# A change to a kernel

A Trainium2 kernel in raw Bass. Each change is traced through the code before it is run; then its result is given, and at the end why.

## The inputs

The reference program's inputs, by name, type and shape:

~~~text
x: float32 [8, 512, 256]
ctx_1024: float32 [8, 512, 256]
L0_attn_Wk: float32 [128, 256]
L0_attn_bk: float32 [128]
L0_attn_Wv: float32 [128, 256]
L0_attn_bv: float32 [128]
L0_attn_Wq: float32 [128, 256]
L0_attn_bq: float32 [128]
L0_attn_Wo: float32 [256, 128]
L0_attn_bo: float32 [256]
L0_xattn_w_q: float32 [256, 256]
L0_xattn_b_q: float32 [256]
L0_xattn_w_k: float32 [256, 256]
L0_xattn_b_k: float32 [256]
L0_xattn_w_v: float32 [256, 256]
L0_xattn_b_v: float32 [256]
L0_xattn_w_o: float32 [256, 256]
L0_xattn_b_o: float32 [256]
L0_ffn_W_qkv: float32 [256, 768]
L0_ffn_b_qkv: float32 [768]
L0_ffn_W_gate: float32 [256, 8]
L0_ffn_b_gate: float32 [8]
L0_ffn_W_experts: float32 [8, 256, 256]
L0_ffn_b_experts: float32 [8, 256]
~~~

## The kernel

This version passes the check below. Parts that the changes do not touch are left out, as marked.

~~~python
from contextlib import ExitStack
import concourse.bass as bass
from concourse import mybir
F32 = mybir.dt.float32
I32 = mybir.dt.int32
F32R = mybir.dt.float32r
ALU = mybir.AluOpType
ACT = mybir.ActivationFunctionType
AX_X = mybir.AxisListType.X
P = 128
B, T, D = 8, 512, 256
DC = D // P
TB = T // P
MEM = 128
H, HD = 16, 16
G, HG = 4, 4
E = 8
TERMS = 3
ROWS = TERMS * HD
VW = HD + 4
SHIFT = 2
SIDES = 2
PAIRS = H // SIDES
HALF = PAIRS // DC
RING = 3
Q_PART = (0, 0, 1)
K_PART = (0, 1, 0)
GATE_W = P // TB
LATE_COLS = D - HG * HD
EPS = 1e-5
DECAY, RATE = 0.99, 0.01
A_AT = [0, 512, 896, 1152]
PHASES = [("C", 0)] + [ph for n in range(B - 1) for ph in (("C", n + 1), ("S", n))] + [("S", B - 1)]
PHASE = {ph: p for p, ph in enumerate(PHASES)}
SLOTS = G * TB
MAX_LEAD = 6
GROUPS = G * len(PHASES)
LIN_FIRST = {"q1": (-23, 0), "k1": (-23, 1), "v1": (-22, 0), "s0": (-22, 1), "s1": (-21, 0), "s23": (-21, 1),
             "o1": (-20, 0), "y01": (-19, 0), "y23": (-19, 1), "kc0": (-18, 0), "cv0": (-18, 0), "x0": (-17, 1),
             "x1": (-16, 0), "qc0": (-15, 0), "cv1": (-15, 1), "kc1": (-14, 1), "qc1": (-7, 1),
             "stats01": (-19, 1), "stats23": (-18, 0), "aggr": (-18, 0), "root": (-18, 0), "apply01": (-18, 1),
             "apply23": (-18, 1),
             "x_bias": (-21, 0), "x1_bias": (-17, 0), "load_xT": (-21, 1), "load_x": (-12, 0), "load_ctx": (-12, 0)}
LIN_SECOND = {"q1": (-13, 1), "k1": (-6, 1), "v1": (-14, 0), "s0": (-5, 1), "s1": (-4, 1), "s23": (-3, 1),
              "o1": (-2, 1), "y01": (-1, 1), "y23": (0, 1), "kc0": (2, 1), "x0": (4, 0), "x1": (5, 0), "qc0": (6, 1),
              "cv0": (3, 1), "cv1": (4, 1), "kc1": (8, 1), "qc1": (10, 1),
              "stats01": (0, 0), "stats23": (1, 0), "aggr": (1, 0), "root": (1, 1), "apply01": (2, 0), "apply23": (2, 1),
              "x_bias": (-4, 0), "x1_bias": (20, 1), "load_xT": (-4, 0), "load_x": (3, 0), "load_ctx": (12, 0)}
LIN_THIRD = {"q1": (-37, 1), "k1": (-36, 1), "v1": (-41, 1), "s0": (-35, 1), "s1": (-34, 1), "s23": (-33, 1),
# ... lines 50 to 52 left out
LIN = {"q1": (-36, 1), "k1": (-33, 1), "v1": (-32, 1), "s0": (-27, 0), "s1": (-25, 0), "s23": (-24, 0),
# ... lines 54 to 56 left out
       "apply23": (-17, 0),
       "x_bias": (-27, 0), "x1_bias": (7, 0), "load_xT": (-31, 0), "load_x": (-17, 1), "load_ctx": (-1, 0)}
MID_LONG = {"hT0": (20, 0), "hT1": (20, 1), "cy0": (21, 1), "cy1": (22, 1), "x2T0": (27, 0), "x2T1": (28, 0),
            "gate": (29, 0), "gateT": (31, 0), "combT": (33, 1), "be0": (36, 0), "be1": (37, 0), "k3c0": (34, 0), "q3c0": (35, 1),
            "v3a": (38, 0), "v3b": (39, 1), "k3c1": (42, 0), "q3c1": (43, 1),
            "stats01": (22, 1), "stats23": (23, 1), "aggr": (24, 0), "root": (24, 1), "apply01": (25, 1),
            "apply23": (26, 0), "g_exp": (32, 0), "choose": (32, 1), "choose_end": (33, 0)}
MID_SHORT = {"hT0": (17, 0), "hT1": (17, 0), "cy0": (17, 0), "cy1": (17, 1), "x2T0": (19, 0), "x2T1": (19, 0),
# ... lines 65 to 68 left out
LAST = {"sum": (3, 0), "stats01": (4, 0), "stats23": (4, 1), "aggr": (5, 0), "root": (5, 1), "apply01": (7, 0),
        "apply23": (8, 0), "out": (9, 0)}
END = {**LAST, "sum": (-1, 0), "stats01": (-1, 1), "stats23": (1, 0), "aggr": (1, 1)}
MOE_LONG = [(33, 1), (35, 0)] + [(s, 1) for s in (36, 37, 40, 44, 45, 46, 47, 48, 49, 52)] + \
           [(53, 0), (55, 0), (56, 0), (57, 1)]
MOE_FIRST = [(24, 1), (25, 1), (28, 0), (29, 1), (30, 1), (31, 0), (31, 1), (32, 1), (33, 0), (33, 1), (35, 1), (36, 1), (37, 0),
             (39, 0), (40, 0), (41, 0)]
MOE_LAST_BUT_ONE = [(33, 1), (35, 0)] + [(s, 1) for s in (36, 37, 39, 40, 41)] + [(43, 0), (44, 0)] + \
                   [(s, 1) for s in (44, 45, 46, 47, 48)] + [(50, 0), (50, 1)]
MOE_LAST = [(24, 1), (25, 1), (28, 1)] + [(s, 1) for s in range(31, 44)]
MOE_ENTRIES = TB * E // 2 + 2
UNITS_LIN = ("q1", "k1", "v1", "s0", "s1", "s23", "o1", "y01", "y23", "x0", "x1", "kc0", "qc0", "cv0", "cv1", "kc1", "qc1")
UNITS_MID = ("hT0", "hT1", "cy0", "cy1", "x2T0", "x2T1", "k3c0", "q3c0", "gate", "gateT", "k3c1", "q3c1", "v3a", "v3b",
             "combT", "be0", "be1")
FIRST_HALF, LAST_HALF = 2 * -23, 2 * (SLOTS * len(PHASES) + 10)
def start_of(kind, n):
    return SLOTS * PHASE[kind, n]
def lin_table(n):
    return LIN_FIRST if n == 0 else LIN_SECOND if n == 1 else {**LIN, **LIN_THIRD} if n == 2 else LIN
def lin_at(task, n):
    slot, half = lin_table(n)[task]
    return 2 * (slot + (start_of("C", n) if n >= 2 else 0)) + half
def mid_at(task, n):
    slot, half = (MID_SHORT if n in (0, B - 1) else MID_LONG)[task]
    return 2 * (slot + start_of("C", n)) + half
def last_at(task, n):
    slot, half = (END if n == B - 1 else LAST)[task]
    return 2 * (slot + start_of("S", n) + SLOTS) + half
def moe_at(n, k):
    table = MOE_FIRST if n == 0 else MOE_LAST if n == B - 1 else MOE_LAST_BUT_ONE if n == B - 2 else MOE_LONG
    slot, half = table[k]
    return 2 * (slot + start_of("C", n)) + half
def wanted(g):
    return g in (G * PHASE["C", 0] + G - 1, G * PHASE["C", B - 1] + G - 1, GROUPS - 1)
def soon(task, n):
    return task in ("hT0", "hT1", "x2T0", "x2T1") and n in (0, B - 1)
def first_out(task, n):
    return soon(task, n) or task in ("k3c0", "q3c0") and n in (0, B - 1)
def quick(k, n):
    return k == 0 and n == 0 or k == 1 and n in (0, B - 1)
def heads_slot(g):
    return 4 * g + (4 if wanted(g) else 6)
def plan_units():
    halves = {t: [] for t in range(FIRST_HALF, LAST_HALF + 1)}
# ... lines 113 to 129 left out
UNITS = plan_units()
ORDER = [unit for t in sorted(UNITS) for unit in UNITS[t]]
PLACE = {unit: u for u, unit in enumerate(ORDER)}
NORM = ("stats01", "stats23", "aggr", "apply23")
EARLY_OUT = ("s0", "s1", "s23", "v1", "y01", "y23", "cv0", "cv1", "cy0", "cy1", "v3a", "v3b", "shift", "gateT")
SPLITS = ("kc0", "kc1", "qc0", "qc1", "k3c0", "k3c1", "q3c0", "q3c1")
def own_signal(task):
    return task in SPLITS or task in ("be0", "be1", "shift", "heads", "gateT", "x2T0", "x2T1") or task.startswith("moe")
TAKEN = {unit: sum(not own_signal(ORDER[v][0]) for v in range(u % 2, u + 1, 2)) for u, unit in enumerate(ORDER)}
ENTRY = {}
# ... lines 140 to 142 left out
def plan_others():
    halves = {e: {t: [] for t in range(FIRST_HALF, LAST_HALF + 1)} for e in ("dve", "pool", "act", "sp")}
    for n in range(B):
        halves["pool"][lin_at("root", n)].append(("root", 0, n))
        halves["pool"][mid_at("root", n)].append(("root", 1, n))
        halves["pool"][last_at("root", n)].append(("root", 2, n))
        for task in ("sum", "apply01", "apply23"):
            halves["pool" if n + 1 < B else "dve"][last_at(task, n)].append((task, 2, n))
        for task in ("apply01", "apply23"):
            halves["dve" if task == "apply23" and quick(0, n) else "act"][lin_at(task, n)].append((task, 0, n))
            halves["dve" if task == "apply23" and quick(1, n) else "act"][mid_at(task, n)].append((task, 1, n))
        for task in ("stats01", "stats23", "aggr"):
            halves["dve"][lin_at(task, n)].append((task, 0, n))
            halves["dve"][mid_at(task, n)].append((task, 1, n))
            halves["dve"][last_at(task, n)].append((task, 2, n))
        for task in ("choose", "choose_end"):
            halves["dve"][mid_at(task, n)].append((task, 1, n))
        halves["act"][mid_at("g_exp", n)].append(("g_exp", 1, n))
        halves["pool"][lin_at("x_bias", n)].append(("x_bias", 0, n))
        halves["pool"][lin_at("x1_bias", n)].append(("x1_bias", 1, n))
        if n + 1 < B:
            for task in ("load_xT", "load_x", "load_ctx"):
                halves["sp"][lin_at(task, n)].append((task, n + 1))
        halves["sp"][last_at("out", n)].append(("out", n))
        for c in range(DC):
            for layer, at, names in (("C", lin_at, ("kc", "qc")), ("S", mid_at, ("k3c", "q3c"))):
                for kind, name in zip("kq", names):
                    halves["sp"][at(f"{name}{c}", n) + 1].append(("stack_" + kind, 2 * PHASE[layer, n] + c))
    for (task, n), k in ENTRY.items():
        t = mid_at(task, n) if task in ("be0", "be1") else moe_at(n, int(task[3:]))
        halves["pool"][t + 1].append((task, 1, n))
    for g in range(GROUPS):
        halves["act"][2 * (4 * g + 4) + 1].append(("oT", g, None))
        halves["sp"][2 * (4 * g - 2) + 1].insert(0, ("shift", g))
    return halves
OTHERS = plan_others()
FIRST = ("wq1", "wk1", "bq1", "bk1")
EARLY = ("wv1", "bv1", "decay", "wo1", "bo1", "ident")
STAGED = ("we", "wqkv3")
def head_tile(i):
    g, n = i // (HG * TB), i % (HG * TB)
    return g, n // (TB * SIDES), n // SIDES % TB, n % SIDES
def decoder(nc, x, xT, ctxT, w, out):
    with ExitStack() as ctx:
        def sb(name, shape, dt=F32):
            return ctx.enter_context(nc.sbuf_tensor(name, shape, dt))
        def sem(name):
            return ctx.enter_context(nc.semaphore(name))
        W = {name: sb("w_" + name, list(ap.shape)) for name, ap in w.items() if name not in STAGED}
        ident = W["ident"]
# ... lines 193 to 201 left out
        v1 = lin[:, 1280:1280 + TB * MEM].rearrange("p (n m) -> p n m", n=TB)
        headsT = lin[:, 0:DC * T].rearrange("p (c t) -> p c t", c=DC)
        o1T = sb("o1T", [P, T])
        combT = o1T[0:E, :]
        gateT = sb("gateT", [P, P])[:]
        x1 = sb("x1", [P, TB, D])
        x1b = sb("x1b", [P, TB, D])
        x2 = sb("x2", [P, 2, TB, D])
        x2T_part = (sb("x2T_hi", [P, DC, T]), sb("x2T_lo", [P, DC, T]))
        part = {n: sb(n + "_parts", [P, 2, T]) for n in "qk"}
        qs = sb("qs", [P, RING, HALF, T])
        ks = sb("ks", [P, RING, HALF, T])
        v2 = [sb(f"v2_{n}", [P, TB, H * VW + 32 - VW]) for n in range(2)]
        probs = sb("probs", [P, 3, SIDES, T])
        oT = sb("oT", [P, T])
# ... lines 217 to 231 left out
        g_e = sb("g_e", [P, TB, E])
        g_s = sb("g_s", [P, 2, TB])
        g_p = sb("g_p", [P, TB, E])
        above = sb("above", [P, TB, E, E])
        tied = sb("tied", [P, TB, E, E])
        rank = sb("rank", [P, TB, E])
        comb = sb("comb", [P, TB, E])
        moe = sb("moe", [P, 2, 512])
        we_part = (sb("we_hi", [P, DC, E * D]), sb("we_lo", [P, DC, E * D]))
        w3_part = (sb("w3_hi", [P, DC, 3 * D]), sb("w3_lo", [P, DC, 3 * D]))
        w3_stage = (heads[:].rearrange("p n d -> p (n d)").rearrange("p (c d) -> p c d", c=DC),
                    moe[:, 0, :].rearrange("p (c d) -> p c d", c=DC))
# ... lines 244 to 246 left out
        sc = ctx.enter_context(nc.psum_tensor("sc", [P, SIDES, 512], F32))
        mx = ctx.enter_context(nc.psum_tensor("mx", [P, 3, 512], F32))
        ms = ctx.enter_context(nc.psum_tensor("ms", [P, 2, 512], F32))
        op = ctx.enter_context(nc.psum_tensor("op", [P, 512], F32))
        w_first, w_in, w_late, we_in = sem("w_first"), sem("w_in"), sem("w_late"), sem("we_in")
        scaled, we_cut, w3_in, w3_cut, fills = sem("scaled"), sem("we_cut"), sem("w3_in"), sem("w3_cut"), sem("fills")
        x_in, xT_in, ctx_in, y_out = sem("x_in"), sem("xT_in"), sem("ctx_in"), sem("y_out")
        stack_in = {"k": sem("stack_k_in"), "q": sem("stack_q_in")}
        shift_in = [sem(f"shift_in{n}") for n in range(2)]
        ms_t = [sem(f"ms_t{n}") for n in range(2)]
        ms_out = [sem(f"ms_out{n}") for n in range(2)]
        max_t, max_out = sem("max_t"), sem("max_out")
        score, exp_out, pv, oT_out = sem("score"), sem("exp_out"), sem("pv"), sem("oT_out")
        part_high = {"k": sem("k_high"), "q": sem("q_high")}
        part_low = {"k": sem("k_low"), "q": sem("q_low")}
# ... lines 262 to 267 left out
        g_step, g_exp = sem("g_step"), sem("g_exp")
        moe_out, acc = sem("moe_out"), sem("acc")
        LN_STEPS = (12, 12, 10)
        G_STEPS = 12
        LATE = tuple(n for n in w if n not in FIRST + EARLY + STAGED)
        block = ctx.enter_context(nc.Block())
        def unit_bank(unit):
            return ms[:, PLACE[unit] % 2, :]
        def wait_unit(eng, *unit):
            eng.wait_ge(ms_t[PLACE[unit] % 2], PLACE[unit] // 2 + 1)
        def wait_unit_out(eng, task, n):
            if task in SPLITS:
                eng.wait_ge(part_low[task[0]], half_stack(task, n) + 1)
            elif task in ("be0", "be1") or task.startswith("moe"):
                eng.wait_ge(moe_out, 2 * ENTRY[task, n] + 2)
            elif task == "shift":
                eng.wait_ge(shift_out, n + 1)
            elif task == "heads":
                eng.wait_ge(heads_out, n + 1)
            elif task == "gateT":
                eng.wait_ge(g_step, G_STEPS * n + 1)
            elif task in ("x2T0", "x2T1"):
                eng.wait_ge(x2_low, DC * n + int(task[3]) + 1)
            else:
                eng.wait_ge(ms_out[PLACE[task, n] % 2], TAKEN[task, n])
        def half_stack(task, n):
            return 2 * PHASE["S" if "3" in task else "C", n] + int(task[-1])
        def stack_of(g):
            return 2 * (g // G) + g % G // 2
        @block.sync
        def _(sp):
            def load(name, n):
                if name == "load_xT":
                    if n >= 1:
                        wait_unit(sp, "k1", n - 1)
                        wait_unit(sp, "v1", n - 1)
                    sp.dma_start(xT_s[:], xT[n:n + 1].rearrange("o (c p) t -> p (o c) t", p=P)).then_inc(xT_in, 16)
                elif name == "load_x":
                    if n >= 1:
                        sp.wait_ge(ln_out[0], TB * n)
                    sp.dma_start(x_s[:], x[n:n + 1].rearrange("o (n p) d -> p (o n) d", p=P)).then_inc(x_in, 16)
                else:
                    if n >= 1:
                        wait_unit(sp, "kc1", n - 1)
                        wait_unit(sp, "cv1", n - 1)
                    sp.dma_start(ctxT_s[:], ctxT[n:n + 1].rearrange("o (c p) t -> p (o c) t", p=P)).then_inc(ctx_in, 16)
            def stack(name, e):
                dst, which = (ks, K_PART) if name == "k" else (qs, Q_PART)
                sp.wait_ge(part_low[name], e + 1)
                if e == 0:
                    sp.wait_ge(fills, 5)
                if e >= RING:
                    sp.wait_ge(score, 2 * 8 * (e - RING + 1))
                    sp.wait_ge(max_t, 32 * (e - RING + 1))
                for side in range(SIDES if (name, e) != ("q", 0) else 1):
                    for r in range(TERMS):
                        at = 64 * side + HD * r
                        sp.dma_start(dst[at:at + HD, e % RING, :, :],
                                     part[name][64 * side:64 * side + 64, which[r], :]).then_inc(stack_in[name], 16)
            def shift(g):
                sp.wait_ge(shift_out, g + 1)
                wide = HG // SIDES
                first = wide * (g % 2)
                for side in range(SIDES):
                    at = 64 * side + ROWS
                    rows = SHIFT * wide * TB
                    sp.dma_start(qs[at:at + SHIFT, stack_of(g) % RING, first:first + wide, :]
                                 .rearrange("a h (n t) -> a (h n) t", n=TB),
                                 shift_r[rows * side:rows * side + rows, g % 2, :]).then_inc(shift_in[g % 2], 16)
            def output(n):
                if n + 1 < B:
                    sp.wait_ge(ln_out[2], TB * (n + 1))
                    sp.dma_start(out[n:n + 1].rearrange("o (n p) d -> p (o n) d", p=P), x2[:, n % 2, :, :]).then_inc(y_out, 16)
                else:
                    for h in range(2):
                        sp.wait_ge(ln_out[2], TB * n + 2 * h + 2)
                        sp.dma_start(out[n:n + 1, 2 * h * P:2 * h * P + 2 * P].rearrange("o (n p) d -> p (o n) d", p=P),
                                     x2[:, n % 2, 2 * h:2 * h + 2, :]).then_inc(y_out, 16)
# ... lines 346 to 353 left out
            for k in range(2):
                sp.dma_start(w3_stage[k], w["wqkv3"][:, :, W3_COLS[k]]).then_inc(w3_in, 16)
            for c in range(DC):
                sp.dma_start(we_stage[c], w["we"][:, c, :]).then_inc(we_in, 16)
            for t in range(FIRST_HALF, LAST_HALF + 1):
                for task, n in OTHERS["sp"][t]:
                    if task == "shift":
                        shift(n)
# ... lines 362 to 369 left out
        def _(pe):
            def mm(dst, lhsT, rhs, first, last):
                return nc.tensor.matmul(dst, lhsT, rhs, start=first, stop=last, skip_group_check=True)
            def busy(times, wide, bank=op):
                a, b = (oT[:, 0:P], oT[:, 0:wide]) if bank is op else (ident[:], W["decay"][:, 0:wide])
                for _ in range(times):
                    mm(bank[:, 0:wide], a, b, True, True)
            def project(dst, wt, src, cols):
                for c in range(DC):
                    last = mm(dst, wt[:, c, cols], src[:, c, :], c == 0, c == DC - 1)
                return last
# ... lines 381 to 410 left out
            def unit(task, n):
# ... lines 412 to 481 left out
                elif task in ("v3a", "v3b"):
# ... lines 483 to 485 left out
                    if n == 0:
                        pe.wait_ge(w3_cut, 4)
                    last = project_part_rows(bank, D, x2T_part, w3_part, slice(2 * D, 3 * D), (2 * h, 2 * h + 1))
                elif task == "gate":
# ... lines 490 to 492 left out
                elif task == "gateT":
                    wait_unit_out(pe, "gate", n)
                    last = nc.tensor.transpose(bank[:, 0:P], gateT, ident[:])
                elif task == "combT":
                    pe.wait_ge(g_step, G_STEPS * (n + 1))
                    for t in range(TB):
                        last = nc.tensor.transpose(bank[0:E, t * P:t * P + P], comb[:, t, :], ident[:])
                elif task in ("be0", "be1"):
                    wait_unit_out(pe, "combT", n)
                    for j in range(2):
                        t = 2 * int(task[2]) + j
                        last = mm(bank[:, j * D:j * D + D], combT[:, t * P:t * P + P], W["be"][:], True, True)
                else:
                    k = int(task[3:])
                    t, pair = k // (E // 2), k % (E // 2)
# ... lines 508 to 515 left out
                last.then_inc(ms_t[u % 2], 1)
            def max_tiles(i):
                g, pair, t, _ = head_tile(i)
                e = stack_of(g)
                if i % 32 == 0:
                    for name in "kq":
                        pe.wait_ge(stack_in[name], 16 * TERMS * SIDES * (e + 1))
                if i >= 2:
                    pe.wait_ge(max_out, i - 1)
                for side in range(SIDES):
                    at = 64 * side
                    mm(mx[:, (i + side) % 3, :], qs[at:at + ROWS, e % RING, 2 * (g % 2) + pair, t * P:t * P + P].bitcast(F32R),
                       ks[at:at + ROWS, e % RING, 2 * (g % 2) + pair, :].bitcast(F32R), True, True).then_inc(max_t, 1)
            def scores(s, h):
                g, kb = s // TB, s % TB
                e = stack_of(g)
                if 2 * s + h >= 1:
                    pe.wait_ge(exp_out, 2 * s + h)
                if kb == 0 and h == 0:
                    pe.wait_ge(shift_in[g % 2], 16 * SIDES * (g // 2 + 1))
                for side in range(SIDES):
                    at = 64 * side
                    last = mm(sc[:, side, :],
                              ks[at:at + ROWS + SHIFT, e % RING, 2 * (g % 2) + h, kb * P:kb * P + P].bitcast(F32R),
                              qs[at:at + ROWS + SHIFT, e % RING, 2 * (g % 2) + h, :].bitcast(F32R), True, True)
                last.then_inc(score, 1)
            def values(s):
                g, kb = s // TB, s % TB
                p = g // G
                pe.wait_ge(exp_out, 2 * s + 2)
                if s % SLOTS == 0:
                    layer, n = PHASES[p]
                    for name in ("cv0", "cv1") if layer == "C" else ("v3a", "v3b"):
                        wait_unit_out(pe, name, n)
                if kb == 0 and g >= 1:
                    pe.wait_ge(oT_out, g)
                for j in range(HG):
                    at = (HG * (g % G) + j) * VW
                    last = mm(op[32 * j:32 * j + 32, :], v2[p % 2][:, kb, at:at + 32],
                              probs[:, (2 * s + j // 2) % 3, j % 2, :], kb == 0, kb == TB - 1)
                last.then_inc(pv, 1)
# ... lines 557 to 590 left out
        def _(act):
            def copy(dst, src, bias=None):
                if bias is None:
                    return nc.scalar.activation(dst, src, ACT.Copy)
                return nc.scalar.activation(dst, src, ACT.Identity, bias=bias, scale=1.0)
            def high(task, n):
                name, c = task[0], int(task[-1])
                e = half_stack(task, n)
                bias = {"kc": W["bk2"], "qc": bq2, "k3": W["bk3"], "q3": bq3}[task[0:2]]
                if e >= 1:
                    act.wait_ge(stack_in[name], 16 * TERMS * SIDES * e)
                wait_unit(act, task, n)
                copy(part[name][:, 0, :].bitcast(F32R), unit_bank((task, n)), bias[:, c:c + 1]).then_inc(part_high[name], 1)
            def take_out(task, n):
                bank = unit_bank((task, n))
                done = ms_out[PLACE[task, n] % 2]
                if task in ("q1", "k1"):
                    if n >= 1:
                        wait_unit(act, "qc1", n - 1)
                    wait_unit(act, task, n)
                    copy(q1T if task == "q1" else k1T, bank, W["b" + task][:, 0:1]).then_inc(done, 1)
                elif task == "o1":
                    wait_unit(act, task, n)
                    copy(o1T[:], bank).then_inc(done, 1)
                elif task in ("x0", "x1"):
                    wait_unit(act, task, n)
                    copy(x1T[:, int(task[1]), :], bank).then_inc(done, 1)
                elif task in ("hT0", "hT1"):
                    wait_unit(act, task, n)
                    copy(headsT[:, int(task[2]), :], bank).then_inc(done, 1)
                elif task in ("x2T0", "x2T1"):
                    wait_unit(act, task, n)
                    copy(x2T_part[0][:, int(task[3]), :].bitcast(F32R), bank).then_inc(x2_high, 1)
                elif task == "gate":
                    wait_unit(act, task, n)
                    copy(gateT, bank[:, 0:P]).then_inc(done, 1)
                elif task == "combT":
                    wait_unit(act, task, n)
                    copy(combT, bank[0:E, :]).then_inc(done, 1)
                elif task in ("be0", "be1"):
                    k = ENTRY[task, n]
                    wait_unit(act, task, n)
                    if k >= 2:
                        act.wait_ge(acc, 2 * (k - 1))
                    copy(moe[:, k % 2, :], bank).then_inc(moe_out, 2)
                elif task.startswith("moe"):
                    k = ENTRY[task, n]
                    t, pair = int(task[3:]) // (E // 2), int(task[3:]) % (E // 2)
                    wait_unit(act, task, n)
                    act.wait_ge(g_step, G_STEPS * (n + 1))
                    if k >= 2:
                        act.wait_ge(acc, 2 * (k - 1))
                    for j in range(2):
                        e = 2 * pair + j
                        nc.scalar.activation(moe[:, k % 2, j * D:j * D + D], bank[:, j * D:j * D + D], ACT.Copy,
                                             scale=comb[:, t, e:e + 1]).then_inc(moe_out, 1)
            def exps(s, h):
                act.wait_ge(score, 2 * s + h + 1)
                if s - 1 + h >= 1:
                    act.wait_ge(pv, s - 1 + h)
                nc.scalar.activation(probs[:, (2 * s + h) % 3, :, :], sc[:], ACT.Exp).then_inc(exp_out, 1)
# ... lines 652 to 678 left out
            for t in range(FIRST_HALF, LAST_HALF + 1):
# ... lines 680 to 707 left out
                if t == lin_at("qc0", 0) + 1:
                    act.wait_ge(part_low["q"], 1)
                    for i in range(TERMS):
                        act.dma_start(qs[64 + HD * i:64 + HD * i + HD, 0, :, :],
                                      part["q"][64:128, Q_PART[i], :]).then_inc(stack_in["q"], 16)
                if t == lin_at("kc1", 0) + 1:
                    act.wait_ge(we_in, 16 * DC)
                    for c in range(DC):
                        copy(we_part[0][:, c, :].bitcast(F32R), we_stage[c]).then_inc(we_cut, 1)
                    for k in range(2):
                        copy(w3_part[0][:, :, W3_COLS[k]].bitcast(F32R), w3_stage[k]).then_inc(w3_cut, 1)
        @block.vector
        def _(dve):
            def low(task, n):
# ... lines 722 to 725 left out
                nc.vector.scalar_tensor_tensor(out=part[name][:, 1, :].bitcast(F32R), in0=unit_bank((task, n)),
                                               scalar=bias[:, c:c + 1], in1=part[name][:, 0, :], op0=ALU.add,
                                               op1=ALU.subtract).then_inc(part_low[name], 1)
            def values_in(dst, task, n, h, bias):
                return nc.vector.tensor_tensor(
# ... lines 731 to 877 left out
            def choose(n):
                def g_wait(k):
                    dve.wait_ge(g_step, G_STEPS * n + k)
                wide = [P, TB, E]
                dve.wait_ge(g_exp, n + 1)
                nc.vector.tensor_reduce(g_s[:, 0, :], g_e[:], AX_X, ALU.add).then_inc(g_step, 1)
                g_wait(4)
                nc.vector.reciprocal(g_s[:, 1, :], g_s[:, 0, :]).then_inc(g_step, 1)
                g_wait(5)
                nc.vector.tensor_tensor(g_p[:], g_e[:],
                                        g_s[:, 1, :].rearrange("p (n o) -> p n o", o=1).broadcast_to(wide),
                                        ALU.mult).then_inc(g_step, 1)
                g_wait(6)
                mine = g_p[:].rearrange("p n (e o) -> p n e o", o=1).broadcast_to([P, TB, E, E])
                theirs = g_p[:].rearrange("p n (o e) -> p n o e", o=1).broadcast_to([P, TB, E, E])
                nc.vector.tensor_tensor(above[:], theirs, mine, ALU.is_gt).then_inc(g_step, 1)
                nc.vector.tensor_tensor(tied[:], theirs, mine, ALU.is_equal).then_inc(g_step, 1)
            def choose_end(n):
                def g_wait(k):
                    dve.wait_ge(g_step, G_STEPS * n + k)
                g_wait(8)
                earlier = W["earlier"][:].rearrange("p (o m) -> p o m", o=1).broadcast_to([P, TB, E * E])
                nc.vector.tensor_tensor(tied[:].rearrange("p n e m -> p n (e m)"),
                                        tied[:].rearrange("p n e m -> p n (e m)"), earlier, ALU.mult) \
                    .then_inc(g_step, 1)
                g_wait(9)
                nc.vector.tensor_tensor(above[:], above[:], tied[:], ALU.add).then_inc(g_step, 1)
                g_wait(10)
                nc.vector.tensor_reduce(rank[:], above[:], AX_X, ALU.add).then_inc(g_step, 1)
                g_wait(11)
                if n >= 1:
                    dve.wait_ge(moe_out, 2 * MOE_ENTRIES * n)
                nc.vector.scalar_tensor_tensor(out=comb[:], in0=rank[:], scalar=2.0, in1=g_p[:],
                                               op0=ALU.is_lt, op1=ALU.mult).then_inc(g_step, 1)
            nc.vector.memset(oT[:], 0.0).then_inc(zeros, 1)
            dve.wait_ge(w_in, 16 * len(EARLY))
            for t in range(FIRST_HALF, LAST_HALF + 1):
                s, h = t // 2, t % 2
                if t == lin_at("kc0", 0) + 1:
                    dve.wait_ge(w_late, 16 * len(LATE))
                    dve.wait_ge(fills, 5)
                if t == 2 * G:
                    dve.wait_ge(w3_cut, 4)
                units = UNITS.get(t - 1, [])
                first = [unit for unit in units if h == 0 and unit[0] in EARLY_OUT or first_out(*unit) or
                         unit[0] == "heads" and wanted(unit[1])]
                sooner = [o for o in OTHERS["dve"][t] if quick(o[1], o[2]) and o[0] in NORM and (h == 0 or o[0] == "apply23")]
# ... lines 925 to 946 left out
        def _(pool):
# ... lines 948 to 1004 left out
            for t in range(FIRST_HALF, LAST_HALF + 1):
                if t == lin_at("x1_bias", 0):
                    pool.wait_ge(w_late, 16 * len(LATE))
                if t == lin_at("kc1", 0) + 1:
                    for c in range(DC):
                        pool.wait_ge(we_cut, DC + c)
                        nc.gpsimd.tensor_tensor(we_part[1][:, c, :].bitcast(F32R), we_stage[c], we_part[0][:, c, :],
                                                ALU.subtract).then_inc(we_cut, 1)
                    pool.wait_ge(w3_cut, 2)
                    for k in range(2):
                        nc.gpsimd.tensor_tensor(w3_part[1][:, :, W3_COLS[k]].bitcast(F32R), w3_stage[k],
                                                w3_part[0][:, :, W3_COLS[k]], ALU.subtract).then_inc(w3_cut, 1)
                for task, k, n in OTHERS["pool"][t]:
                    if task in ("sum", "root", "apply01", "apply23"):
# ... lines 1019 to 1021 left out
def by_chunk(a):
    return a.reshape(DC, P, -1).transpose(1, 0, 2)
def head_rows(a):
    return a.reshape(DC, H // DC // SIDES, SIDES, HD, -1).transpose(0, 2, 3, 1, 4).reshape(D, -1)
def kernel(**inputs):
    import numpy as np
    import concourse.bacc as bacc
    from concourse.bass_utils import run_bass_kernel_spmd as run
    def arr(name):
        return np.asarray(inputs[name])
    def rows(a):
        return np.broadcast_to(a.reshape(1, -1), (P, a.size))
    x, ctx = arr("x"), arr("ctx_1024")
    attn, cross, ffn = "L0_attn_", "L0_xattn_", "L0_ffn_"
    wqkv, bqkv = arr(ffn + "W_qkv"), arr(ffn + "b_qkv")
    lag = np.arange(T)[None, :] - 1 - np.arange(P)[:, None]
    weights = {
        "wq1": by_chunk(arr(attn + "Wq").T), "wk1": by_chunk(arr(attn + "Wk").T), "wv1": by_chunk(arr(attn + "Wv").T),
        "bq1": arr(attn + "bq").reshape(P, 1), "bk1": arr(attn + "bk").reshape(P, 1), "bv1": rows(arr(attn + "bv")),
        "wo1": arr(attn + "Wo").T, "bo1": rows(arr(attn + "bo")),
        "wq2": by_chunk(head_rows(arr(cross + "w_q")).T), "wk2": by_chunk(head_rows(arr(cross + "w_k")).T),
        "wv2": by_chunk(arr(cross + "w_v").T), "wo2": by_chunk(arr(cross + "w_o").T),
        "bq2": head_rows(arr(cross + "b_q")).reshape(DC, P).T, "bk2": head_rows(arr(cross + "b_k")).reshape(DC, P).T,
        "bv2": rows(arr(cross + "b_v")), "bo2": rows(arr(cross + "b_o")),
        "wqkv3": by_chunk(np.concatenate([head_rows(wqkv[:, :D].T).T, head_rows(wqkv[:, D:2 * D].T).T, wqkv[:, 2 * D:]], 1)),
        "bq3": head_rows(bqkv[:D]).reshape(DC, P).T, "bk3": head_rows(bqkv[D:2 * D]).reshape(DC, P).T,
        "bv3": rows(bqkv[2 * D:]),
        "wg": np.pad(by_chunk(arr(ffn + "W_gate")), ((0, 0), (0, 0), (0, P // TB - E))), "bg": rows(arr(ffn + "b_gate")),
        "we": by_chunk(arr(ffn + "W_experts").transpose(1, 0, 2).reshape(D, E * D)),
        "be": arr(ffn + "b_experts"),
        "ident": np.eye(P, dtype=np.float32),
        "decay": np.where(lag >= 0, RATE * DECAY ** np.maximum(lag, 0.0), 0.0).astype(np.float32),
        "earlier": rows((np.arange(E)[None, :] < np.arange(E)[:, None]).astype(np.float32)),
    }
    arrays = {"in_x": x, "in_xT": x.transpose(0, 2, 1), "in_ctxT": ctx.transpose(0, 2, 1)}
    arrays.update({"in_" + n: a for n, a in weights.items()})
    arrays = {n: np.ascontiguousarray(a) for n, a in arrays.items()}
    nc = bacc.Bacc("TRN2", target_bir_lowering=False, num_devices=1)
    ap = {n: nc.dram_tensor(n, a.shape, F32, kind="ExternalInput").ap() for n, a in arrays.items()}
    out = nc.dram_tensor("out_0", x.shape, F32, kind="ExternalOutput").ap()
    decoder(nc, ap["in_x"], ap["in_xT"], ap["in_ctxT"], {n: ap["in_" + n] for n in weights}, out)
    r = run(nc, [arrays], core_ids=[0])
    return r.results[0]["out_0"]
~~~

## The check

Each version is built for the chip and then run in the instruction-level simulator with its race detector on. The run must end, and the outputs must be finite and agree with the reference within bounds. A version can fail by a data race, a semaphore race, a deadlock, NaN or inf, wrong values, a read of memory that it has not written, or a refusal by the build. The simulator fills memory that was never written with NaN and refuses most reads of bytes that still belong to an earlier tile. The race detector takes semaphore waits and drains, with what follows from them, as order. Queue order serves between TensorE's matmuls and transposes, except in the row-tile case below; on another engine it does not order a compute instruction's write after an earlier compute instruction's read, whatever the distance. It also counts as data races, when nothing orders them, two engines on one PSUM bank and 32-partition quadrant, reads included; two matmuls from different row tiles of one tiling mode into one bank and quadrant; and two Pool instructions in which different Q7 cores both read or both write the same 16 partitions, the cores being counted from each operand's start partition. A wait on an engine's compute instruction covers its earlier compute instructions. Most reads of SBUF or PSUM bytes last written under another tensor's name are refused, padding included.

## Change 1, to the kernel above

~~~diff
--- before.py
+++ after.py
@@ -21,8 +21,8 @@
 SHIFT = 2
 SIDES = 2
 PAIRS = H // SIDES
-HALF = PAIRS // DC
-RING = 3
+WIDE = HG // SIDES
+RING = 5
 Q_PART = (0, 0, 1)
 K_PART = (0, 1, 0)
 GATE_W = P // TB
@@ -37,12 +37,12 @@
 GROUPS = G * len(PHASES)
 LIN_FIRST = {"q1": (-23, 0), "k1": (-23, 1), "v1": (-22, 0), "s0": (-22, 1), "s1": (-21, 0), "s23": (-21, 1),
              "o1": (-20, 0), "y01": (-19, 0), "y23": (-19, 1), "kc0": (-18, 0), "cv0": (-18, 0), "x0": (-17, 1),
-             "x1": (-16, 0), "qc0": (-15, 0), "cv1": (-15, 1), "kc1": (-14, 1), "qc1": (-7, 1),
+             "x1": (-16, 0), "qc0": (-15, 0), "cv1": (-15, 1), "kc1": (-14, 1), "qc1": (-6, 1),
              "stats01": (-19, 1), "stats23": (-18, 0), "aggr": (-18, 0), "root": (-18, 0), "apply01": (-18, 1),
              "apply23": (-18, 1),
              "x_bias": (-21, 0), "x1_bias": (-17, 0), "load_xT": (-21, 1), "load_x": (-12, 0), "load_ctx": (-12, 0)}
-LIN_SECOND = {"q1": (-13, 1), "k1": (-6, 1), "v1": (-14, 0), "s0": (-5, 1), "s1": (-4, 1), "s23": (-3, 1),
-              "o1": (-2, 1), "y01": (-1, 1), "y23": (0, 1), "kc0": (2, 1), "x0": (4, 0), "x1": (5, 0), "qc0": (6, 1),
+LIN_SECOND = {"q1": (-13, 1), "k1": (-5, 1), "v1": (-14, 0), "s0": (-4, 1), "s1": (-3, 0), "s23": (-3, 1),
+              "o1": (-2, 1), "y01": (-1, 1), "y23": (0, 1), "kc0": (1, 1), "x0": (4, 0), "x1": (5, 0), "qc0": (6, 1),
               "cv0": (3, 1), "cv1": (4, 1), "kc1": (8, 1), "qc1": (10, 1),
               "stats01": (0, 0), "stats23": (1, 0), "aggr": (1, 0), "root": (1, 1), "apply01": (2, 0), "apply23": (2, 1),
               "x_bias": (-4, 0), "x1_bias": (20, 1), "load_xT": (-4, 0), "load_x": (3, 0), "load_ctx": (12, 0)}
@@ -57,7 +57,7 @@
        "apply23": (-17, 0),
        "x_bias": (-27, 0), "x1_bias": (7, 0), "load_xT": (-31, 0), "load_x": (-17, 1), "load_ctx": (-1, 0)}
 MID_LONG = {"hT0": (20, 0), "hT1": (20, 1), "cy0": (21, 1), "cy1": (22, 1), "x2T0": (27, 0), "x2T1": (28, 0),
-            "gate": (29, 0), "gateT": (31, 0), "combT": (33, 1), "be0": (36, 0), "be1": (37, 0), "k3c0": (34, 0), "q3c0": (35, 1),
+            "gate": (29, 0), "gateT": (31, 0), "combT": (34, 0), "be0": (36, 0), "be1": (37, 0), "k3c0": (34, 0), "q3c0": (35, 1),
             "v3a": (38, 0), "v3b": (39, 1), "k3c1": (42, 0), "q3c1": (43, 1),
             "stats01": (22, 1), "stats23": (23, 1), "aggr": (24, 0), "root": (24, 1), "apply01": (25, 1),
             "apply23": (26, 0), "g_exp": (32, 0), "choose": (32, 1), "choose_end": (33, 0)}
@@ -167,7 +167,9 @@
         for c in range(DC):
             for layer, at, names in (("C", lin_at, ("kc", "qc")), ("S", mid_at, ("k3c", "q3c"))):
                 for kind, name in zip("kq", names):
-                    halves["sp"][at(f"{name}{c}", n) + 1].append(("stack_" + kind, 2 * PHASE[layer, n] + c))
+                    t, g = at(f"{name}{c}", n), 4 * PHASE[layer, n] + 2 * c
+                    halves["sp"][t + 1].append(("stack_" + kind, g))
+                    halves["sp"][max(t + 1, 2 * 4 * (g + 1 - RING + 1) + 2) if g >= RING else t + 1].append(("stack_" + kind, g + 1))
     for (task, n), k in ENTRY.items():
         t = mid_at(task, n) if task in ("be0", "be1") else moe_at(n, int(task[3:]))
         halves["pool"][t + 1].append((task, 1, n))
@@ -178,7 +180,7 @@
 OTHERS = plan_others()
 FIRST = ("wq1", "wk1", "bq1", "bk1")
 EARLY = ("wv1", "bv1", "decay", "wo1", "bo1", "ident")
-STAGED = ("we", "wqkv3")
+STAGED = ("we", "wqkv3", "be")
 def head_tile(i):
     g, n = i // (HG * TB), i % (HG * TB)
     return g, n // (TB * SIDES), n // SIDES % TB, n % SIDES
@@ -202,15 +204,15 @@
         v1 = lin[:, 1280:1280 + TB * MEM].rearrange("p (n m) -> p n m", n=TB)
         headsT = lin[:, 0:DC * T].rearrange("p (c t) -> p c t", c=DC)
         o1T = sb("o1T", [P, T])
-        combT = o1T[0:E, :]
+        combT = sb("combT", [TERMS * E, T])[:]
         gateT = sb("gateT", [P, P])[:]
         x1 = sb("x1", [P, TB, D])
         x1b = sb("x1b", [P, TB, D])
         x2 = sb("x2", [P, 2, TB, D])
         x2T_part = (sb("x2T_hi", [P, DC, T]), sb("x2T_lo", [P, DC, T]))
         part = {n: sb(n + "_parts", [P, 2, T]) for n in "qk"}
-        qs = sb("qs", [P, RING, HALF, T])
-        ks = sb("ks", [P, RING, HALF, T])
+        qs = sb("qs", [P, RING, WIDE, T])
+        ks = sb("ks", [P, RING, WIDE, T])
         v2 = [sb(f"v2_{n}", [P, TB, H * VW + 32 - VW]) for n in range(2)]
         probs = sb("probs", [P, 3, SIDES, T])
         oT = sb("oT", [P, T])
@@ -232,11 +234,13 @@
         g_e = sb("g_e", [P, TB, E])
         g_s = sb("g_s", [P, 2, TB])
         g_p = sb("g_p", [P, TB, E])
-        above = sb("above", [P, TB, E, E])
-        tied = sb("tied", [P, TB, E, E])
         rank = sb("rank", [P, TB, E])
         comb = sb("comb", [P, TB, E])
         moe = sb("moe", [P, 2, 512])
+        above, tied = (moe[:, 0, k * TB * E * E:(k + 1) * TB * E * E].rearrange("p (n e f) -> p n e f", n=TB, e=E) for k in range(2))
+        comb3 = sb("comb3", [P, TB, TERMS * E])
+        be_part = sb("be_part", [TERMS * E, D])
+        be_stage = moe[0:TERMS * E, 1, 0:D]
         we_part = (sb("we_hi", [P, DC, E * D]), sb("we_lo", [P, DC, E * D]))
         w3_part = (sb("w3_hi", [P, DC, 3 * D]), sb("w3_lo", [P, DC, 3 * D]))
         w3_stage = (heads[:].rearrange("p n d -> p (n d)").rearrange("p (c d) -> p c d", c=DC),
@@ -249,6 +253,7 @@
         ms = ctx.enter_context(nc.psum_tensor("ms", [P, 2, 512], F32))
         op = ctx.enter_context(nc.psum_tensor("op", [P, 512], F32))
         w_first, w_in, w_late, we_in = sem("w_first"), sem("w_in"), sem("w_late"), sem("we_in")
+        be_in, be_cut = sem("be_in"), sem("be_cut")
         scaled, we_cut, w3_in, w3_cut, fills = sem("scaled"), sem("we_cut"), sem("w3_in"), sem("w3_cut"), sem("fills")
         x_in, xT_in, ctx_in, y_out = sem("x_in"), sem("xT_in"), sem("ctx_in"), sem("y_out")
         stack_in = {"k": sem("stack_k_in"), "q": sem("stack_q_in")}
@@ -268,7 +273,7 @@
         g_step, g_exp = sem("g_step"), sem("g_exp")
         moe_out, acc = sem("moe_out"), sem("acc")
         LN_STEPS = (12, 12, 10)
-        G_STEPS = 12
+        G_STEPS, COMB_STEP = 15, 12
         LATE = tuple(n for n in w if n not in FIRST + EARLY + STAGED)
         block = ctx.enter_context(nc.Block())
         def unit_bank(unit):
@@ -292,8 +297,6 @@
                 eng.wait_ge(ms_out[PLACE[task, n] % 2], TAKEN[task, n])
         def half_stack(task, n):
             return 2 * PHASE["S" if "3" in task else "C", n] + int(task[-1])
-        def stack_of(g):
-            return 2 * (g // G) + g % G // 2
         @block.sync
         def _(sp):
             def load(name, n):
@@ -311,27 +314,27 @@
                         wait_unit(sp, "kc1", n - 1)
                         wait_unit(sp, "cv1", n - 1)
                     sp.dma_start(ctxT_s[:], ctxT[n:n + 1].rearrange("o (c p) t -> p (o c) t", p=P)).then_inc(ctx_in, 16)
-            def stack(name, e):
+            def stack(name, g):
                 dst, which = (ks, K_PART) if name == "k" else (qs, Q_PART)
-                sp.wait_ge(part_low[name], e + 1)
-                if e == 0:
+                first = 32 * (g % 2)
+                sp.wait_ge(part_low[name], g // 2 + 1)
+                if g == 0:
                     sp.wait_ge(fills, 5)
-                if e >= RING:
-                    sp.wait_ge(score, 2 * 8 * (e - RING + 1))
-                    sp.wait_ge(max_t, 32 * (e - RING + 1))
-                for side in range(SIDES if (name, e) != ("q", 0) else 1):
+                if g >= RING:
+                    sp.wait_ge(score, 2 * TB * (g - RING + 1))
+                    sp.wait_ge(max_t, HG * TB * (g - RING + 1))
+                for side in range(SIDES if (name, g) != ("q", 0) else 1):
                     for r in range(TERMS):
                         at = 64 * side + HD * r
-                        sp.dma_start(dst[at:at + HD, e % RING, :, :],
-                                     part[name][64 * side:64 * side + 64, which[r], :]).then_inc(stack_in[name], 16)
+                        src = 64 * side + first
+                        sp.dma_start(dst[at:at + HD, g % RING, :, :],
+                                     part[name][src:src + 32, which[r], :]).then_inc(stack_in[name], 16)
             def shift(g):
                 sp.wait_ge(shift_out, g + 1)
-                wide = HG // SIDES
-                first = wide * (g % 2)
                 for side in range(SIDES):
                     at = 64 * side + ROWS
-                    rows = SHIFT * wide * TB
-                    sp.dma_start(qs[at:at + SHIFT, stack_of(g) % RING, first:first + wide, :]
+                    rows = SHIFT * WIDE * TB
+                    sp.dma_start(qs[at:at + SHIFT, g % RING, :, :]
                                  .rearrange("a h (n t) -> a (h n) t", n=TB),
                                  shift_r[rows * side:rows * side + rows, g % 2, :]).then_inc(shift_in[g % 2], 16)
             def output(n):
@@ -355,6 +358,7 @@
                 sp.dma_start(w3_stage[k], w["wqkv3"][:, :, W3_COLS[k]]).then_inc(w3_in, 16)
             for c in range(DC):
                 sp.dma_start(we_stage[c], w["we"][:, c, :]).then_inc(we_in, 16)
+            sp.dma_start(be_stage, w["be"]).then_inc(be_in, 16)
             for t in range(FIRST_HALF, LAST_HALF + 1):
                 for task, n in OTHERS["sp"][t]:
                     if task == "shift":
@@ -496,12 +500,15 @@
                 elif task == "combT":
                     pe.wait_ge(g_step, G_STEPS * (n + 1))
                     for t in range(TB):
-                        last = nc.tensor.transpose(bank[0:E, t * P:t * P + P], comb[:, t, :], ident[:])
+                        last = nc.tensor.transpose(bank[0:TERMS * E, t * P:t * P + P], comb3[:, t, :], ident[:])
                 elif task in ("be0", "be1"):
                     wait_unit_out(pe, "combT", n)
+                    if n == 0:
+                        pe.wait_ge(be_cut, 3)
                     for j in range(2):
                         t = 2 * int(task[2]) + j
-                        last = mm(bank[:, j * D:j * D + D], combT[:, t * P:t * P + P], W["be"][:], True, True)
+                        last = mm(bank[:, j * D:j * D + D], combT[:, t * P:t * P + P].bitcast(F32R), be_part[:].bitcast(F32R),
+                                  True, True)
                 else:
                     k = int(task[3:])
                     t, pair = k // (E // 2), k % (E // 2)
@@ -516,19 +523,17 @@
                 last.then_inc(ms_t[u % 2], 1)
             def max_tiles(i):
                 g, pair, t, _ = head_tile(i)
-                e = stack_of(g)
-                if i % 32 == 0:
+                if i % (HG * TB) == 0:
                     for name in "kq":
-                        pe.wait_ge(stack_in[name], 16 * TERMS * SIDES * (e + 1))
+                        pe.wait_ge(stack_in[name], 16 * TERMS * SIDES * (g + 1))
                 if i >= 2:
                     pe.wait_ge(max_out, i - 1)
                 for side in range(SIDES):
                     at = 64 * side
-                    mm(mx[:, (i + side) % 3, :], qs[at:at + ROWS, e % RING, 2 * (g % 2) + pair, t * P:t * P + P].bitcast(F32R),
-                       ks[at:at + ROWS, e % RING, 2 * (g % 2) + pair, :].bitcast(F32R), True, True).then_inc(max_t, 1)
+                    mm(mx[:, (i + side) % 3, :], qs[at:at + ROWS, g % RING, pair, t * P:t * P + P].bitcast(F32R),
+                       ks[at:at + ROWS, g % RING, pair, :].bitcast(F32R), True, True).then_inc(max_t, 1)
             def scores(s, h):
                 g, kb = s // TB, s % TB
-                e = stack_of(g)
                 if 2 * s + h >= 1:
                     pe.wait_ge(exp_out, 2 * s + h)
                 if kb == 0 and h == 0:
@@ -536,8 +541,8 @@
                 for side in range(SIDES):
                     at = 64 * side
                     last = mm(sc[:, side, :],
-                              ks[at:at + ROWS + SHIFT, e % RING, 2 * (g % 2) + h, kb * P:kb * P + P].bitcast(F32R),
-                              qs[at:at + ROWS + SHIFT, e % RING, 2 * (g % 2) + h, :].bitcast(F32R), True, True)
+                              ks[at:at + ROWS + SHIFT, g % RING, h, kb * P:kb * P + P].bitcast(F32R),
+                              qs[at:at + ROWS + SHIFT, g % RING, h, :].bitcast(F32R), True, True)
                 last.then_inc(score, 1)
             def values(s):
                 g, kb = s // TB, s % TB
@@ -598,7 +603,7 @@
                 e = half_stack(task, n)
                 bias = {"kc": W["bk2"], "qc": bq2, "k3": W["bk3"], "q3": bq3}[task[0:2]]
                 if e >= 1:
-                    act.wait_ge(stack_in[name], 16 * TERMS * SIDES * e)
+                    act.wait_ge(stack_in[name], 2 * 16 * TERMS * SIDES * e)
                 wait_unit(act, task, n)
                 copy(part[name][:, 0, :].bitcast(F32R), unit_bank((task, n)), bias[:, c:c + 1]).then_inc(part_high[name], 1)
             def take_out(task, n):
@@ -626,7 +631,7 @@
                     copy(gateT, bank[:, 0:P]).then_inc(done, 1)
                 elif task == "combT":
                     wait_unit(act, task, n)
-                    copy(combT, bank[0:E, :]).then_inc(done, 1)
+                    copy(combT.bitcast(F32R), bank[0:TERMS * E, :]).then_inc(done, 1)
                 elif task in ("be0", "be1"):
                     k = ENTRY[task, n]
                     wait_unit(act, task, n)
@@ -637,7 +642,9 @@
                     k = ENTRY[task, n]
                     t, pair = int(task[3:]) // (E // 2), int(task[3:]) % (E // 2)
                     wait_unit(act, task, n)
-                    act.wait_ge(g_step, G_STEPS * (n + 1))
+                    act.wait_ge(g_step, G_STEPS * n + COMB_STEP)
+                    if n == 0:
+                        act.wait_ge(be_cut, 3)
                     if k >= 2:
                         act.wait_ge(acc, 2 * (k - 1))
                     for j in range(2):
@@ -709,7 +716,7 @@
                     act.wait_ge(part_low["q"], 1)
                     for i in range(TERMS):
                         act.dma_start(qs[64 + HD * i:64 + HD * i + HD, 0, :, :],
-                                      part["q"][64:128, Q_PART[i], :]).then_inc(stack_in["q"], 16)
+                                      part["q"][64:96, Q_PART[i], :]).then_inc(stack_in["q"], 16)
                 if t == lin_at("kc1", 0) + 1:
                     act.wait_ge(we_in, 16 * DC)
                     for c in range(DC):
@@ -890,25 +897,37 @@
                 g_wait(6)
                 mine = g_p[:].rearrange("p n (e o) -> p n e o", o=1).broadcast_to([P, TB, E, E])
                 theirs = g_p[:].rearrange("p n (o e) -> p n o e", o=1).broadcast_to([P, TB, E, E])
-                nc.vector.tensor_tensor(above[:], theirs, mine, ALU.is_gt).then_inc(g_step, 1)
-                nc.vector.tensor_tensor(tied[:], theirs, mine, ALU.is_equal).then_inc(g_step, 1)
+                if n >= 1:
+                    dve.wait_ge(acc, 2 * MOE_ENTRIES * n)
+                else:
+                    dve.wait_ge(w3_cut, 4)
+                nc.vector.tensor_tensor(above, theirs, mine, ALU.is_gt).then_inc(g_step, 1)
+                nc.vector.tensor_tensor(tied, theirs, mine, ALU.is_equal).then_inc(g_step, 1)
             def choose_end(n):
                 def g_wait(k):
                     dve.wait_ge(g_step, G_STEPS * n + k)
                 g_wait(8)
                 earlier = W["earlier"][:].rearrange("p (o m) -> p o m", o=1).broadcast_to([P, TB, E * E])
-                nc.vector.tensor_tensor(tied[:].rearrange("p n e m -> p n (e m)"),
-                                        tied[:].rearrange("p n e m -> p n (e m)"), earlier, ALU.mult) \
+                nc.vector.tensor_tensor(tied.rearrange("p n e m -> p n (e m)"),
+                                        tied.rearrange("p n e m -> p n (e m)"), earlier, ALU.mult) \
                     .then_inc(g_step, 1)
                 g_wait(9)
-                nc.vector.tensor_tensor(above[:], above[:], tied[:], ALU.add).then_inc(g_step, 1)
+                nc.vector.tensor_tensor(above, above, tied, ALU.add).then_inc(g_step, 1)
                 g_wait(10)
-                nc.vector.tensor_reduce(rank[:], above[:], AX_X, ALU.add).then_inc(g_step, 1)
+                nc.vector.tensor_reduce(rank[:], above, AX_X, ALU.add).then_inc(g_step, 1)
                 g_wait(11)
                 if n >= 1:
                     dve.wait_ge(moe_out, 2 * MOE_ENTRIES * n)
                 nc.vector.scalar_tensor_tensor(out=comb[:], in0=rank[:], scalar=2.0, in1=g_p[:],
                                                op0=ALU.is_lt, op1=ALU.mult).then_inc(g_step, 1)
+                g_wait(COMB_STEP)
+                if n >= 1:
+                    wait_unit(dve, "combT", n - 1)
+                nc.vector.tensor_copy(comb3[:, :, 0:E].bitcast(F32R), comb[:]).then_inc(g_step, 1)
+                g_wait(COMB_STEP + 1)
+                nc.vector.tensor_tensor(comb3[:, :, E:2 * E].bitcast(F32R), comb[:], comb3[:, :, 0:E],
+                                        ALU.subtract).then_inc(g_step, 1)
+                nc.vector.tensor_copy(comb3[:, :, 2 * E:3 * E].bitcast(F32R), comb3[:, :, 0:E]).then_inc(g_step, 1)
             nc.vector.memset(oT[:], 0.0).then_inc(zeros, 1)
             dve.wait_ge(w_in, 16 * len(EARLY))
             for t in range(FIRST_HALF, LAST_HALF + 1):
@@ -918,6 +937,13 @@
                     dve.wait_ge(fills, 5)
                 if t == 2 * G:
                     dve.wait_ge(w3_cut, 4)
+                    dve.wait_ge(be_in, 16)
+                    nc.vector.tensor_copy(be_part[:].bitcast(F32R), be_stage).then_inc(be_cut, 1)
+                    dve.wait_ge(be_cut, 1)
+                    nc.vector.tensor_scalar(be_stage, be_stage, W["side"][:, 0:1], None, ALU.mult).then_inc(be_cut, 1)
+                    dve.wait_ge(be_cut, 2)
+                    nc.vector.scalar_tensor_tensor(out=be_part[:].bitcast(F32R), in0=be_part[:], scalar=W["side"][:, 1:2],
+                                                   in1=be_stage, op0=ALU.mult, op1=ALU.add).then_inc(be_cut, 1)
                 units = UNITS.get(t - 1, [])
                 first = [unit for unit in units if h == 0 and unit[0] in EARLY_OUT or first_out(*unit) or
                          unit[0] == "heads" and wanted(unit[1])]
@@ -1022,7 +1048,7 @@
 def by_chunk(a):
     return a.reshape(DC, P, -1).transpose(1, 0, 2)
 def head_rows(a):
-    return a.reshape(DC, H // DC // SIDES, SIDES, HD, -1).transpose(0, 2, 3, 1, 4).reshape(D, -1)
+    return a.reshape(DC, 2, WIDE, SIDES, HD, -1).transpose(0, 3, 1, 4, 2, 5).reshape(D, -1)
 def kernel(**inputs):
     import numpy as np
     import concourse.bacc as bacc
@@ -1048,7 +1074,8 @@
         "bv3": rows(bqkv[2 * D:]),
         "wg": np.pad(by_chunk(arr(ffn + "W_gate")), ((0, 0), (0, 0), (0, P // TB - E))), "bg": rows(arr(ffn + "b_gate")),
         "we": by_chunk(arr(ffn + "W_experts").transpose(1, 0, 2).reshape(D, E * D)),
-        "be": arr(ffn + "b_experts"),
+        "be": np.tile(arr(ffn + "b_experts"), (TERMS, 1)),
+        "side": np.repeat(np.array([[0, 1], [0, 1], [1, -1]], np.float32), E, 0),
         "ident": np.eye(P, dtype=np.float32),
         "decay": np.where(lag >= 0, RATE * DECAY ** np.maximum(lag, 0.0), 0.0).astype(np.float32),
         "earlier": rows((np.arange(E)[None, :] < np.arange(E)[:, None]).astype(np.float32)),
~~~

### Trace

1. The diff in order.
 - `HALF` becomes `WIDE` = 2, and `RING` goes 3 -> 5: `qs`, `ks`.
 - Slots of `qc1`, `k1`, `s0`, `s1`, `kc0` and `combT` move.
 - SP's plan carries two stack tasks per half-stack, g and g + 1.
 - `be` becomes staged; `side` is a new weight.
 - `combT` gets its own tensor. `above`/`tied` move into `moe[:, 0]`. New: `comb3`, `be_part`, `be_stage` in `moe[0:24, 1]`.
 - New semaphores `be_in`, `be_cut`; `G_STEPS` 15, `COMB_STEP` 12.
 - `stack(name, g)`, `shift`, `max_tiles` and `scores` are indexed by g; the wait in `high` is doubled and the ACT q stack reads rows 64:96.
 - `combT`/`be` units use three F32R terms; the `moe` take-out waits for `COMB_STEP` and `be_cut`.
 - `choose`/`choose_end` use the new buffers and add three instructions; DVE cuts `be` at t = 8.
 - `head_rows` is permuted anew; the host arrays `be` and `side` change.

2. Space. `qs` and `ks` each go from 3\*4\*512\*4 = 24576 to 5\*2\*512\*4 = 20480 bytes, freeing 8192. `above`/`tied` free 2048 and `W["be"]` 1024. `combT` adds 2048, `comb3` 384, `be_part` 1024, `side` 8. The total shrinks.

3. Does the row permutation match the DMA? `reshape(DC, 2, WIDE, SIDES, HD, -1).transpose(0, 3, 1, 4, 2, 5)` puts a row at 64\*side + 32\*(g%2) + 2\*hd + pair. The DMA reads `part[name][src:src + 32]` with `src = 64 * side + first`, first = 0 or 32, into [16, 2, 512]: 32 rows become (hd, pair). The head is 8c + 4(g%2) + 2\*pair + side, the same one the old index `2 * (g % 2) + pair` selected. The bias goes through the same function with a last axis of 1. The values agree.

4. Are ring slots free when rewritten? For g = 5 the waits are score >= 8\*1 and max_t >= 16\*1. One group makes 4\*2 = 8 score increments and 8 calls of two sides = 16 max_t increments, so group 0 is finished. For g = 55 they are 8\*51 and 16\*51, which finish groups 0 to 50; slot 0 was group 50's. `shift(g)` has no score wait of its own, but `shift_out` for g comes from max tiles of g, which come after `stack_in` for g, which comes after those score waits. That closes too.

5. Can SP block in a cycle? For g = 4 the plan's test `if g >= RING` is false, so stack 5 is placed at t + 1 = 4 (`kc0` of n = 1 at (1,1), t = 3) and waits for score 8, which PE reaches at about t = 7. `shift(1)` at t = 5 stands behind it, and PE needs that shift only for scores at slot 4. The stacks of groups 0 to 3 stand earlier. That is a delay, with no cycle in the printed lines. For g = 6, stack 7 is placed at 2\*4\*3 + 2 = 26, after group 2's scores end at t = 23.

6. `part` reuse: `act.wait_ge(stack_in[name], 2 * 16 * TERMS * SIDES * e)` is 192e. After e half-stacks exactly 2e stacks of 96 have been issued, so this is a full total and `part` is free. The q total includes ACT's three DMAs for group 0: 48 + 48 = 96.

7. Now the other wait on the same semaphore: `pe.wait_ge(stack_in[name], 16 * TERMS * SIDES * (g + 1))`. For g = 0 it is 96. Which increments exist then? At `kc0` of n = 0 (t = -36), SP's half -35 holds both ("stack_k", 0) and ("stack_k", 1), since g = 0 < RING. `stack("k", 0)` waits for part_low >= 1 and fills, then issues six DMAs. `stack("k", 1)` waits for `part_low[name], 1 // 2 + 1` = 1, already met, and 1 < 5 skips the ring waits. It issues six more at once, all adding 16 to `stack_k_in`. Twelve DMAs worth 192 are in flight while PE waits for 96.

8. Does anything separate the two sets? Before the change, the next half-stack's DMAs followed `part_low` e + 2, hence `high`, which waited for all 96(e + 1) increments; no newer increment could fill an older wait. Now that wait stands only before the next half-stack, after both groups. SP has no `stack_in` wait between stacks 0 and 1. The Trainium skill's DMA page says that two DMAs in flight on one semaphore let a wait pass before the first has landed, and that nothing orders DMAs across the 16 engines. Sharing SP's queue does not help. So 96 can be made of parts of group 1's increments while a group 0 row is missing.

9. Is it repeated? q at `qc0`, n = 0: SP issues three for group 0 and six for group 1, and ACT three more; wait 96 against 192 possible. Group 2 with 3: wait 288 while 384 can come. For g = 8 (even) the plan may put g + 1 later, but no wait on the first set stands between them either. `shift_in`, by contrast, has one semaphore per parity. The mixture holds for every name.

10. The `be` path. DMA into `be_stage`, `be_in` 16, `tensor_copy` to `be_part`, be_cut 1; `be_stage` times side 0 gives (0, 0, be), be_cut 2; then be_part\*side1 + be_stage gives (hi, hi, be - hi), be_cut 3. `side` is in LATE, waited for by DVE at t = -35. `comb3` is (hi, lo, hi), so the three products are right. `moe[:, 1]` is overwritten only after be_cut 3, directly or through PE's `be` unit.

11. `above`/`tied` in `moe[:, 0]`. The columns are 0:256 and 256:512. For n = 1 the wait is acc >= 36, all 18 entries added; for n = 0, w3_cut 4 frees `w3_stage`. The first new entry waits for g_step 15n + 12, past the last read of `above` at step 11. Steps 13 to 15 complete `comb3`; 15(n + 1) gates the transpose, and `wait_unit(dve, "combT", n - 1)` guards its rewrite. The acc wait cannot cycle for a middle n: the last MOE_LONG unit is at C(n-1) + 57.5 = C(n) + 25.5, before choose at 32.5. The fills' extents and `plan_units` are left out.

12. Weighing. The buffers, counts and values close. What remains is step 7: a wait at 96 that increments of two groups' DMAs can meet, present from the first trip on any schedule, because both sets are issued with no order between them and the wait. A data race on `qs`/`ks` is its consequence; the wait itself is the earlier fault. The forecast is a semaphore race on `stack_in`.

Verdict before the run: it fails with a semaphore race (chance of passing: 14 in 100).

### Result

The version failed with a semaphore race.

~~~text
SemaphoreRace: PE (I-1588) waits for semaphore $115 stack_k_in >= 96, which can be met by SP (I-83) (incremented it to 16), SP (I-84) (incremented it to 32), SP (I-85) (incremented it to 48), SP (I-86) (incremented it to 64), SP (I-87) (incremented it to 80), SP (I-88) (incremented it to 96) and also by SP (I-90) (incremented it to 112), SP (I-91) (incremented it to 128), SP (I-92) (incremented it to 144), SP (I-93) (incremented it to 160), SP (I-94) (incremented it to 176), SP (I-95) (incremented it to 192): on hardware the wait may pass after either.
~~~

## Trying a fix

Step 7 found it: PE's `stack_k_in >= 96` is group 0's wait, I-83 to I-88 are the six DMAs of `stack("k", 0)`, and I-90 to I-95 those of `stack("k", 1)`. Each parity of g needs its own semaphore, as `shift_in` has; step 9's q side likewise.

~~~diff
--- before.py
+++ after.py
@@ -257,5 +257,5 @@
         scaled, we_cut, w3_in, w3_cut, fills = sem("scaled"), sem("we_cut"), sem("w3_in"), sem("w3_cut"), sem("fills")
         x_in, xT_in, ctx_in, y_out = sem("x_in"), sem("xT_in"), sem("ctx_in"), sem("y_out")
-        stack_in = {"k": sem("stack_k_in"), "q": sem("stack_q_in")}
+        stack_in = {name: [sem(f"stack_{name}_in{n}") for n in range(2)] for name in "kq"}
         shift_in = [sem(f"shift_in{n}") for n in range(2)]
         ms_t = [sem(f"ms_t{n}") for n in range(2)]
@@ -329,5 +329,5 @@
                         src = 64 * side + first
                         sp.dma_start(dst[at:at + HD, g % RING, :, :],
-                                     part[name][src:src + 32, which[r], :]).then_inc(stack_in[name], 16)
+                                     part[name][src:src + 32, which[r], :]).then_inc(stack_in[name][g % 2], 16)
             def shift(g):
                 sp.wait_ge(shift_out, g + 1)
@@ -526,5 +526,5 @@
                 if i % (HG * TB) == 0:
                     for name in "kq":
-                        pe.wait_ge(stack_in[name], 16 * TERMS * SIDES * (g + 1))
+                        pe.wait_ge(stack_in[name][g % 2], 16 * TERMS * SIDES * (g // 2 + 1))
                 if i >= 2:
                     pe.wait_ge(max_out, i - 1)
@@ -604,5 +604,6 @@
                 bias = {"kc": W["bk2"], "qc": bq2, "k3": W["bk3"], "q3": bq3}[task[0:2]]
                 if e >= 1:
-                    act.wait_ge(stack_in[name], 2 * 16 * TERMS * SIDES * e)
+                    for arrived in stack_in[name]:
+                        act.wait_ge(arrived, 16 * TERMS * SIDES * e)
                 wait_unit(act, task, n)
                 copy(part[name][:, 0, :].bitcast(F32R), unit_bank((task, n)), bias[:, c:c + 1]).then_inc(part_high[name], 1)
@@ -717,5 +718,5 @@
                     for i in range(TERMS):
                         act.dma_start(qs[64 + HD * i:64 + HD * i + HD, 0, :, :],
-                                      part["q"][64:96, Q_PART[i], :]).then_inc(stack_in["q"], 16)
+                                      part["q"][64:96, Q_PART[i], :]).then_inc(stack_in["q"][0], 16)
                 if t == lin_at("kc1", 0) + 1:
                     act.wait_ge(we_in, 16 * DC)
~~~

Group g + 2 on the same semaphore needs the next `part_low`, hence `high`, which now waits for 96e on both parities, so its increments follow all that PE's wait for g counts. Group 0 of q still totals 48 + 48. Two more semaphores are taken and no issue order changes. The risk is a left-out use of `stack_in`, or a second fault in the `be` path or in the left-out plan and fills that this race hid. Chance of passing: 83 in 100.

The patched version passed the check.

The pass bears out that the mixed total on `stack_k_in` was the reported fault, and no second fault showed; it was not run on a chip. The patch cures the fault: the increments that PE's wait for a group does not count now come on its semaphore only after all those that it counts. It gives up no overlap and no part of the change, and takes two more semaphores. An SP wait on `stack_in` between the two stacks would also do, but would hold back the second set. Which hunks were needed was not tested one by one.

## Why change 1 failed

The deciding rule is in the message and in the Trainium skill's DMA page: DMAs in flight must not share a semaphore whose wait is for only some of them. Before the change `high` protected these lines, since it waited for the full total before the next stack could be issued.

A chip can be harmed (not run): that page records stale reads from such early passes, so `max_tiles` could multiply rows of `ks` or `qs` that have not landed.

The trace in hindsight. Steps 7 and 8 decided it and hold. Step 9's q case and the later groups share the cause; the message does not name them. The patched version keeps the row permutation, the ring of 5, the `be` split and `above`/`tied` inside `moe`, so its pass settles the doubts of steps 3, 4, 5, 10 and 11 for the simulator only. Step 4's link from max tiles to `shift_out` and step 11's fills and `plan_units` rested on left-out lines.

To carry over. When a transfer set is split into parts that are waited for separately, check whether the next part is issued only after the wait on the previous one has passed, or only after all the increments which that wait counts have arrived. If neither holds and both parts count on one semaphore, an intermediate total does not say which part landed.
